# A change to a kernel

A Trainium2 kernel in raw Bass. Each change is traced through the code before it is run; then its result is given, and at the end why.

## The inputs

The reference program's inputs, by name, type and shape:

~~~text
x: float32 [32, 112, 512]
ctx_2048: float32 [32, 375, 512]
mask_BxS2_bf1: bool [32, 375]
L0_xattn_Wq: float32 [512, 512]
L0_xattn_Wk: float32 [512, 512]
L0_xattn_Wv: float32 [512, 512]
L0_xattn_Wo: float32 [512, 512]
L0_xattn_ln_gamma: float32 [512]
L0_xattn_ln_beta: float32 [512]
L0_xattn_gate: float32 [1]
~~~

## The kernel

This version passes the check below.

~~~python
from contextlib import ExitStack
import concourse.bass as bass
from concourse import mybir
F32 = mybir.dt.float32
F32R = mybir.dt.float32r
U8 = mybir.dt.uint8
ALU = mybir.AluOpType
ACT = mybir.ActivationFunctionType
B, T, S, D = 32, 112, 375, 512
HEADS, HD = 16, 32
KT = D // 128
HC = 128 // HD
ST, SP_ = 3, 125
SE = S + 1
GB = 4
GROUPS = B // GB
GN = GB * T
SLOTS = B * KT
LOOP = 2 * KT
SCALE = float(HD) ** -0.5
EPS = 1e-5
LOWEST = -3.4e38
PASSES = ((0, 0), (0, 1), (1, 0))
def xattn(nc, xT, x, ctx, mask, wqT, wkT, wvT, woT, gamma, beta, gate, out):
    es = ExitStack()
    with es:
        def sb(name, shape, dt=F32):
            return es.enter_context(nc.sbuf_tensor(name, shape, dt))
        def sem(name):
            return es.enter_context(nc.semaphore(name))
        w_kvo = [sb(f"w_{w}", [128, 2, KT, D], F32R) for w in "kvo"]
        wk, wv, wo = w_kvo
        qT = sb("qT", [128, B, KT, T])
        flat = qT[:, :, :, :].rearrange("p b c t -> p (b c t)")
        WN = KT * D
        raw0 = B * KT * T - 4 * WN
        raw_k, raw_v, raw_o, raw_q = [
            flat[:, raw0 + i * WN:raw0 + (i + 1) * WN].rearrange("p (c n) -> p c n", c=KT)
            for i in (1, 2, 3, 0)]
        RAW_GROUP = raw0 // (KT * GN)
        shared_r = sb("shared_r", [128, 2 * WN + 4 * KT * GN], F32R)
        def cut_r(at, *shape):
            n = 1
            for k in shape:
                n *= k
            names = "abcd"[:len(shape)]
            ap = shared_r[:, at:at + n].rearrange(
                f"p ({' '.join(names)}) -> p {' '.join(names)}", **dict(zip(names, shape)))
            return at + n, ap
        at, wq = cut_r(0, 2, KT, D)
        at, xr = cut_r(at, 2, 2, KT, GN)
        at, cT = cut_r(0, 2, 2, KT, SE)
        at, kT = cut_r(at, 2, 2, SE)
        at, qr = cut_r(at, 2, 2, KT, T)
        at, oT = cut_r(at, 2, 2, KT, T)
        shared_f = sb("shared_f", [128, 2 * ST * D + 2 * HC * S + HC * ST * T])
        xraw = shared_f[:, 0:2 * KT * GN].rearrange("p (g c n) -> p g c n", g=2, c=KT)
        v_sb = shared_f[:, 0:2 * ST * D].rearrange("p (b j n) -> p b j n", b=2, j=ST)
        at = 2 * ST * D
        prob = shared_f[:, at:at + 2 * HC * S].rearrange("p (q h s) -> p q h s", q=2, h=HC)
        at += 2 * HC * S
        probT = shared_f[:, at:at + HC * ST * T].rearrange("p (i t) -> p i t", t=T)
        cn = sb("cn", [128, 2, ST, D])
        xy = sb("xy", [128, 2, D])
        mask_u8 = sb("mask_u8", [128, 2, S], U8)
        mask_b = sb("mask_b", [128, 2, S])
        ident = sb("ident", [128, 128])
        gam = sb("gam", [128, KT])
        bet = sb("bet", [128, KT])
        gat = sb("gat", [128, 1])
        bias_kv = sb("bias_kv", [128, 2, KT])
        stats = sb("stats", [128, ST, 6])
        mv = sb("mv", [128, 2, ST, 2])
        half = sb("half", [128, ST])
        vare = sb("vare", [128, ST])
        rs0 = sb("rs0", [128, ST])
        tmp = sb("tmp", [128, ST])
        rstd = sb("rstd", [128, ST])
        nmean = sb("nmean", [128, ST])
        top = sb("top", [128, 2, HC])
        ntop = sb("ntop", [128, 2, HC])
        den = sb("den", [128, 2, HC])
        rden = sb("rden", [128, 2, HC])
        bank = [es.enter_context(nc.psum_tensor(f"bank{i}", [128, 512], F32)) for i in range(8)]
        KB, VO, PA, PX = 4, 5, 6, 7
        ld_const = sem("ld_const")
        ld_w = {w: sem(f"ld_w{w}") for w in "qkvo"}
        ld_xT = [sem(f"ld_xT{i}") for i in range(2)]
        ld_ctx = [sem(f"ld_ctx{i}") for i in range(2)]
        ld_x = [sem(f"ld_x{i}") for i in range(2)]
        ld_mask = [sem(f"ld_mask{i}") for i in range(2)]
        stored = [sem(f"stored{i}") for i in range(2)]
        ident_done = sem("ident_done")
        ident_step = sem("ident_step")
        pad_done = sem("pad_done")
        wq_hi = sem("wq_hi")
        wq_done = sem("wq_done")
        xr_hi = sem("xr_hi")
        xr_done = sem("xr_done")
        w_hi = sem("w_hi")
        w_done = sem("w_done")
        q_mm = sem("q_mm")
        q_out = sem("q_out")
        bias_mm = sem("bias_mm")
        bias_done = sem("bias_done")
        gate_done = sem("gate_done")
        bn_step = sem("bn_step")
        stats_done = sem("stats_done")
        ln_step = sem("ln_step")
        ln_done = sem("ln_done")
        qr_step = sem("qr_step")
        qr_done = sem("qr_done")
        mask_step = sem("mask_step")
        mask_done = sem("mask_done")
        c_mm = sem("c_mm")
        c_hi = sem("c_hi")
        c_done = sem("c_done")
        k_mm = sem("k_mm")
        k_hi = sem("k_hi")
        k_done = sem("k_done")
        v_mm = sem("v_mm")
        v_done = sem("v_done")
        s_mm = sem("s_mm")
        max_step = sem("max_step")
        max_done = sem("max_done")
        exp_done = sem("exp_done")
        rden_done = sem("rden_done")
        prob_done = sem("prob_done")
        t_mm = [sem(f"t_mm{i}") for i in range(3)]
        t_done = [sem(f"t_done{i}") for i in range(3)]
        pv_mm = sem("pv_mm")
        o_hi = sem("o_hi")
        o_done = sem("o_done")
        y_mm = sem("y_mm")
        y_done = sem("y_done")
        passed = sem("passed")
        block = es.enter_context(nc.Block())
        xT_v = xT.rearrange("(c p) n -> p c n", p=128)
        ctx_v = ctx.rearrange("b (j p) d -> b p j d", p=SP_)
        wT = {"q": wqT, "k": wkT, "v": wvT, "o": woT}
        def live(i, k, shift, count):
            return not isinstance(i, int) or 0 <= k * i + shift < count
        def wait_apart(engine, s, value):
            engine.wait_ge(s, value)
            if not isinstance(value, int):
                engine.sem_inc(passed)
        def slots(engine, slot, first=-1, last=SLOTS // LOOP + 1):
            for i in range(first, 1):
                for r in range(LOOP):
                    slot(i, r)
            with engine.Fori(1, SLOTS // LOOP - 1) as i:
                for r in range(LOOP):
                    slot(i, r)
            for i in range(SLOTS // LOOP - 1, last):
                for r in range(LOOP):
                    slot(i, r)
        def v_item(r):
            b, u = r // KT, r % KT
            return {2: (b + 1, 0), 3: (b + 1, 1), 0: (b, 2), 1: (b, None)}[u]
        @block.sync
        def _(sync):
            def load_xT(i, g):
                sync.dma_start(xraw[:, g, :, :], xT_v[:, :, bass.ds(i * (2 * GN) + g * GN, GN)]) \
                    .then_inc(ld_xT[g], 16)
            def load_w(w, dst):
                sync.dma_start(dst, wT[w].rearrange("(c p) n -> p c n", p=128)).then_inc(ld_w[w], 16)
            def load_ctx(i, c):
                sync.dma_start(cn[0:SP_, c % 2, :, :], ctx_v[i * 2 + c, :, :, :]) \
                    .then_inc(ld_ctx[c % 2], 16)
            def load_mask(i, c):
                sync.dma_start(mask_u8[0:T, c % 2, :],
                               mask[bass.ds(i * 2 + c, 1), :].partition_broadcast(T)
                               .rearrange("p a s -> p (a s)")) \
                    .then_inc(ld_mask[c % 2], 16)
            def load_x(i, c):
                sync.dma_start(xy[0:T, c % 2, :], x[i * 2 + c, :, :]).then_inc(ld_x[c % 2], 16)
            load_w("q", raw_q)
            load_xT(0, 0)
            sync.dma_start(gam[:, :], gamma).then_inc(ld_const, 16)
            sync.dma_start(bet[:, :], beta).then_inc(ld_const, 16)
            sync.dma_start(gat[:, :], gate.partition_broadcast(128)).then_inc(ld_const, 16)
            load_xT(0, 1)
            load_w("k", raw_k)
            load_w("v", raw_v)
            load_w("o", raw_o)
            for b in (0, 1):
                load_ctx(0, b)
                load_mask(0, b)
                load_x(0, b)
            with sync.Fori(1, GROUPS // 2) as i:
                for g in range(2):
                    wait_apart(sync, xr_done, i * 2 + (g - 1))
                    load_xT(i, g)
            def slot(i, r):
                if r % KT:
                    return
                c = r // KT
                if live(i, 2, c + 2, B) and not (isinstance(i, int) and 2 * i + c + 2 < 2):
                    wait_apart(sync, c_mm, i * LOOP + (r + KT))
                    load_ctx(i, c + 2)
                if live(i, 2, c - 1, B):
                    wait_apart(sync, y_done, i * 2 + c)
                    sync.dma_start(out[i * 2 + (c - 1), :, :], xy[0:T, (c + 1) % 2, :]) \
                        .then_inc(stored[(c + 1) % 2], 16)
                    if live(i, 2, c + 1, B):
                        wait_apart(sync, stored[(c + 1) % 2], (i + c) * 16)
                        load_x(i, c + 1)
                if live(i, 2, c + 2, B) and not (isinstance(i, int) and 2 * i + c + 2 < 2):
                    wait_apart(sync, mask_done, i * 2 + (c + 1))
                    load_mask(i, c + 2)
            slots(sync, slot)
            sync.wait_ge(stored[0], 16 * (B // 2))
            sync.wait_ge(stored[1], 16 * (B // 2))
        @block.gpsimd
        def _(pool):
            pool.memset(ident[:, :], 0.0).then_inc(ident_step, 1)
            pool.memset(half[:, :], -0.5).then_inc(ident_step, 1)
            pool.wait_ge(ident_step, 2)
            pool.affine_select(out=ident[:, :], in_=ident[:, :], compare_op=ALU.not_equal, fill=1.0,
                               base=0, pattern=[[-1, 128]], channel_multiplier=1) \
                .then_inc(ident_done, 1)
            def split_q(i, c):
                src = qT[:, bass.ds(i * 2 + c, 1), :, :].rearrange("p a c t -> p (a c) t")
                if not (isinstance(i, int) and 2 * i + c < 2):
                    wait_apart(pool, s_mm, i * LOOP + (c - 1) * KT)
                pool.tensor_copy(qr[:, c % 2, 0, :, :], src).then_inc(qr_step, 1)
                wait_apart(pool, qr_step, i * 2 + (c + 1))
                pool.tensor_tensor(qr[:, c % 2, 1, :, :], src, qr[:, c % 2, 0, :, :].bitcast(F32),
                                   ALU.subtract).then_inc(qr_done, 1)
            def convert_mask(i, c):
                m = mask_b[0:T, c % 2, :]
                wait_apart(pool, ld_mask[c % 2], (i + c // 2 + 1) * 16)
                if not (isinstance(i, int) and 2 * i + c < 2):
                    wait_apart(pool, max_done, i * LOOP + (c - 1) * KT)
                pool.tensor_scalar(m, mask_u8[0:T, c % 2, :], -1.0, 3e38, ALU.add, ALU.mult) \
                    .then_inc(mask_step, 1)
                wait_apart(pool, mask_step, i * 2 + (c + 1))
                pool.tensor_scalar(m, m, 3e38, None, ALU.mult).then_inc(mask_done, 1)
            def normalise(i, c):
                STEPS = 8
                done = [i * (2 * STEPS) + c * STEPS]
                def then(ins):
                    ins.then_inc(ln_step, 1)
                    done[0] = done[0] + 1
                    wait_apart(pool, ln_step, done[0])
                P = SP_
                wait_apart(pool, stats_done, i * 2 + (c + 1))
                then(pool.tensor_scalar(nmean[:P, :], mv[:P, c % 2, :, 0], -1.0, None, ALU.mult))
                then(pool.tensor_scalar(vare[:P, :], mv[:P, c % 2, :, 1], EPS, None, ALU.add))
                then(pool.tensor_tensor(rs0[:P, :], vare[:P, :], half[:P, :], ALU.pow))
                then(pool.tensor_tensor(tmp[:P, :], vare[:P, :], rs0[:P, :], ALU.mult))
                then(pool.tensor_tensor(tmp[:P, :], tmp[:P, :], rs0[:P, :], ALU.mult))
                then(pool.tensor_scalar(tmp[:P, :], tmp[:P, :], -0.5, 1.5, ALU.mult, ALU.add))
                then(pool.tensor_tensor(rstd[:P, :], tmp[:P, :], rs0[:P, :], ALU.mult))
                for j in range(ST):
                    last = pool.tensor_scalar(cn[:P, c % 2, j, :], cn[:P, c % 2, j, :],
                                              nmean[:P, j:j + 1], rstd[:P, j:j + 1],
                                              ALU.add, ALU.mult)
                last.then_inc(ln_step, 1)
                done[0] = done[0] + 1
                wait_apart(pool, ln_step, done[0])
                pool.sem_inc(ln_done, 1)
            def slot(i, r):
                if r % KT:
                    return
                c = r // KT
                if live(i, 2, c + 1, B):
                    split_q(i, c + 1)
                    convert_mask(i, c + 1)
                if live(i, 2, c + 2, B):
                    normalise(i, c + 2)
            pool.wait_ge(q_out, GROUPS)
            pool.memset(cT[:, :, :, :, S:SE].rearrange("p a b c s -> p (a b c) s").bitcast(F32), 0.0) \
                .then_inc(pad_done, 1)
            slots(pool, slot)
        @block.scalar
        def _(act):
            act.wait_ge(ld_const, 48)
            act.activation(gat[:, :], gat[:, :], ACT.Tanh).then_inc(gate_done, 1)
            for w, raw, dst in (("k", raw_k, wk), ("v", raw_v, wv), ("o", raw_o, wo)):
                act.wait_ge(ld_w[w], 16)
                for k in range(KT):
                    scale = 1.0 if w == "o" else gam[:, k:k + 1]
                    act.activation(dst[:, 0, k, :], raw[:, k, :], ACT.Copy, scale=scale) \
                        .then_inc(w_hi, 1)
            def q_group(i, g):
                for m in range(KT):
                    act.wait_ge(q_mm, i * (2 * KT) + (g * KT + m + 1))
                    dst = qT[:, bass.ds(i * (2 * GB) + g * GB, GB), m, :]
                    last = act.activation(dst, bank[KT * g + m][:, 0:GN]
                                          .rearrange("p (b t) -> p b t", t=T), ACT.Copy)
                last.then_inc(q_out, 1)
            q_group(0, 0)
            q_group(0, 1)
            act.wait_ge(bias_mm, 1)
            act.activation(bias_kv[:, :, :].rearrange("p w m -> p (w m)"), bank[0][:, 0:2 * KT],
                           ACT.Copy).then_inc(bias_done, 1)
            act.wait_ge(wq_done, KT)
            act.wait_ge(w_done, 3 * KT)
            with act.Fori(1, GROUPS // 2) as i:
                for g in range(2):
                    q_group(i, g)
            def slot(i, r):
                if live(i, LOOP, r - 2, SLOTS):
                    p, u = (r - 2) // KT % 2, (r - 2) % KT
                    act.wait_ge(pv_mm, i * LOOP + (r - 1))
                    act.activation(oT[:, p, 0, u, :], bank[VO][:, 0:T], ACT.Identity,
                                   bias=bias_kv[:, 1, u:u + 1]).then_inc(o_hi, 1)
                transposed(i, r, 0)
                if live(i, LOOP, r, SLOTS):
                    act.wait_ge(max_done, i * LOOP + (r + 1))
                    for h in range(HC):
                        last = act.activation(prob[0:T, r % 2, h, :], prob[0:T, r % 2, h, :], ACT.Exp,
                                              bias=ntop[0:T, r % 2, h:h + 1], scale=SCALE,
                                              accum_out=den[0:T, r % 2, h:h + 1])
                    last.then_inc(exp_done, 1)
                c, j = v_item(r)
                if j is not None and live(i, 2, c, B):
                    act.wait_ge(v_mm, i * (2 * ST) + (c * ST + j + 1))
                    act.activation(v_sb[0:SP_, c % 2, j, :], bank[VO][0:SP_, :], ACT.Copy) \
                        .then_inc(v_done, 1)
                transposed(i, r, 2)
                if live(i, LOOP, r + 6, SLOTS):
                    p, k = (r + 6) // KT % 2, (r + 6) % KT
                    act.wait_ge(c_mm, i * LOOP + (r + 7))
                    act.activation(cT[:, p, 0, k, 0:S], bank[PX][:, 0:S], ACT.Copy).then_inc(c_hi, 1)
                if live(i, LOOP, r + 2, SLOTS):
                    q, u = (r + 2) % 2, (r + 2) % KT
                    act.wait_ge(k_mm, i * LOOP + (r + 3))
                    act.activation(kT[:, q, 0, :], bank[KB][:, 0:SE], ACT.Identity,
                                   bias=bias_kv[:, 0, u:u + 1]).then_inc(k_hi, 1)
            def transposed(i, r, g):
                if live(i, LOOP, r - 1, SLOTS):
                    act.wait_ge(t_mm[g], i * LOOP + r)
                    if not isinstance(i, int) or LOOP * i + r - 1 > 0:
                        act.wait_ge(pv_mm, i * LOOP + (r - 1))
                    act.activation(probT[0:SP_, HC * g:HC * g + HC, :].rearrange("p i t -> p (i t)"),
                                   bank[PA][0:SP_, 0:HC * T], ACT.Copy).then_inc(t_done[g], 1)
            slots(act, slot)
        @block.vector
        def _(dve):
            def split(src, hi, lo, s_hi, count, s_done):
                dve.tensor_copy(hi, src).then_inc(s_hi, 1)
                dve.wait_ge(s_hi, count)
                dve.tensor_tensor(lo, src, hi.bitcast(F32), ALU.subtract).then_inc(s_done, 1)
            dve.wait_ge(ld_w["q"], 16)
            for k in range(KT):
                split(raw_q[:, k, :], wq[:, 0, k, :], wq[:, 1, k, :], wq_hi, k + 1, wq_done)
            def x_group(i, g):
                dve.wait_ge(ld_xT[g], (i + 1) * 16)
                if not isinstance(i, int) or i > 0:
                    dve.wait_ge(q_mm, i * (2 * KT) + (g - 1) * KT)
                split(xraw[:, g, :, :], xr[:, g, 0, :, :], xr[:, g, 1, :, :],
                      xr_hi, i * 2 + (g + 1), xr_done)
            x_group(0, 0)
            x_group(0, 1)
            for n, (w, raw, dst) in enumerate((("k", raw_k, wk), ("v", raw_v, wv), ("o", raw_o, wo))):
                for k in range(KT):
                    dve.wait_ge(w_hi, n * KT + k + 1)
                    scale = 1.0 if w == "o" else gam[:, k:k + 1]
                    dve.scalar_tensor_tensor(dst[:, 1, k, :], raw[:, k, :], scale,
                                             dst[:, 0, k, :].bitcast(F32), ALU.mult, ALU.subtract) \
                        .then_inc(w_done, 1)
            with dve.Fori(1, GROUPS // 2) as i:
                for g in range(2):
                    x_group(i, g)
            def slot(i, r):
                if live(i, LOOP, r - 2, SLOTS):
                    p, u = (r - 2) // KT % 2, (r - 2) % KT
                    dve.wait_ge(o_hi, i * LOOP + (r - 1))
                    dve.scalar_tensor_tensor(oT[:, p, 1, u, :], bank[VO][:, 0:T],
                                             bias_kv[:, 1, u:u + 1], oT[:, p, 0, u, :].bitcast(F32),
                                             ALU.add, ALU.subtract).then_inc(o_done, 1)
                if live(i, LOOP, r, SLOTS):
                    q, c = r % 2, r // KT
                    if r % KT == 0:
                        dve.wait_ge(mask_done, i * 2 + (c + 1))
                    wait_apart(dve, s_mm, i * LOOP + (r + 1))
                    if not isinstance(i, int) or LOOP * i + r >= 2:
                        wait_apart(dve, t_mm[2], i * LOOP + (r - 1))
                    for h in range(HC):
                        dve.tensor_tensor_reduce(
                            out=prob[0:T, q, h, :], in0=bank[h][0:T, 0:S], in1=mask_b[0:T, c, :],
                            scale=1.0, scalar=LOWEST, op0=ALU.add, op1=ALU.max,
                            accum_out=top[0:T, q, h:h + 1]).then_inc(max_step, 1)
                    dve.wait_ge(max_step, i * (LOOP * HC) + (r + 1) * HC)
                    dve.tensor_scalar(ntop[0:T, q, :], top[0:T, q, :], -SCALE, None, ALU.mult) \
                        .then_inc(max_done, 1)
                if live(i, LOOP, r - 1, SLOTS):
                    dve.wait_ge(t_mm[1], i * LOOP + r)
                    if not isinstance(i, int) or LOOP * i + r - 1 > 0:
                        dve.wait_ge(pv_mm, i * LOOP + (r - 1))
                    dve.tensor_copy(probT[0:SP_, HC:2 * HC, :].rearrange("p i t -> p (i t)"),
                                    bank[PX][0:SP_, 0:HC * T]).then_inc(t_done[1], 1)
                if r % KT == 0 and live(i, 2, r // KT + 2, B):
                    c = r // KT + 2
                    dve.wait_ge(ld_ctx[c % 2], (i + c // 2 + 1) * 16)
                    if not (isinstance(i, int) and 2 * i + c < 2):
                        dve.wait_ge(ln_done, i * 2 + (c - 1))
                    for j in range(ST):
                        dve.bn_stats(stats[0:SP_, j, :], cn[0:SP_, c % 2, j, :]).then_inc(bn_step, 1)
                    wait_apart(dve, bn_step, i * (2 * ST) + (c + 1) * ST)
                    for j in range(ST):
                        last = dve.bn_aggr(mv[0:SP_, c % 2, j, :], stats[0:SP_, j, :])
                    last.then_inc(stats_done, 1)
                if r % KT == 1 and live(i, 2, r // KT - 1, B):
                    c = r // KT - 1
                    if r == 1:
                        dve.wait_ge(ld_x[1], i * 16)
                    else:
                        dve.wait_ge(ld_x[0], (i + 1) * 16)
                    dve.wait_ge(gate_done, 1)
                    dve.wait_ge(y_mm, i * 2 + (c + 1))
                    dve.scalar_tensor_tensor(xy[0:T, c % 2, :], bank[VO][0:T, :], gat[0:T, 0:1],
                                             xy[0:T, c % 2, :], ALU.mult, ALU.add) \
                        .then_inc(y_done, 1)
                if live(i, LOOP, r, SLOTS):
                    q = r % 2
                    dve.wait_ge(exp_done, i * LOOP + (r + 1))
                    dve.reciprocal(rden[0:T, q, :], den[0:T, q, :]).then_inc(rden_done, 1)
                    dve.wait_ge(rden_done, i * LOOP + (r + 1))
                    for h in range(HC):
                        last = dve.tensor_scalar(prob[0:T, q, h, :], prob[0:T, q, h, :],
                                                 rden[0:T, q, h:h + 1], None, ALU.mult)
                    last.then_inc(prob_done, 1)
                if live(i, LOOP, r + 6, SLOTS):
                    p, k = (r + 6) // KT % 2, (r + 6) % KT
                    dve.wait_ge(c_hi, i * LOOP + (r + 7))
                    dve.tensor_tensor(cT[:, p, 1, k, 0:S], bank[PX][:, 0:S],
                                      cT[:, p, 0, k, 0:S].bitcast(F32), ALU.subtract) \
                        .then_inc(c_done, 1)
                if live(i, LOOP, r + 2, SLOTS):
                    q, u = (r + 2) % 2, (r + 2) % KT
                    dve.wait_ge(k_hi, i * LOOP + (r + 3))
                    dve.scalar_tensor_tensor(kT[:, q, 1, :], bank[KB][:, 0:SE],
                                             bias_kv[:, 0, u:u + 1], kT[:, q, 0, :].bitcast(F32),
                                             ALU.add, ALU.subtract).then_inc(k_done, 1)
            slots(dve, slot)
        @block.tensor
        def _(pe):
            def product(dst, pairs, s_done=None):
                for k, (l, m) in enumerate(pairs):
                    last = pe.matmul(dst, l, m, start=(k == 0), stop=(k == len(pairs) - 1))
                return last
            def q_group(i, g):
                pe.wait_ge(xr_done, i * 2 + (g + 1))
                if not isinstance(i, int) or i > 0:
                    pe.wait_ge(q_out, i * 2 + (g - 1))
                for m in range(KT):
                    product(bank[KT * g + m][:, 0:GN],
                            [(wq[:, a, k, 128 * m:128 * m + 128], xr[:, g, c, k, :])
                             for k in range(KT) for a, c in PASSES]).then_inc(q_mm, 1)
            pe.wait_ge(wq_done, KT)
            q_group(0, 0)
            q_group(0, 1)
            pe.wait_ge(ld_w["k"], 16)
            pe.wait_ge(ld_w["v"], 16)
            pe.wait_ge(ld_const, 48)
            pe.wait_ge(q_out, 1)
            for w, raw in enumerate((raw_k, raw_v)):
                for m in range(KT):
                    last = product(bank[0][:, KT * w + m:KT * w + m + 1],
                                   [(raw[:, k, 128 * m:128 * m + 128], bet[:, k:k + 1])
                                    for k in range(KT)])
            last.then_inc(bias_mm, 1)
            pe.wait_ge(bias_done, 1)
            with pe.Fori(1, GROUPS // 2) as i:
                for g in range(2):
                    q_group(i, g)
            def transpose_probs(i, r, g):
                for e in range(HC):
                    h, j = divmod(HC * g + e, ST)
                    last = pe.transpose(bank[PX if g == 1 else PA][0:SP_, e * T:(e + 1) * T],
                                        prob[0:T, (r - 1) % 2, h, SP_ * j:SP_ * j + SP_],
                                        ident[0:T, 0:T])
                last.then_inc(t_mm[g], 1)
            def slot(i, r):
                here = live(i, LOOP, r, SLOTS)
                before = live(i, LOOP, r - 1, SLOTS)
                if here:
                    c, u, q = r // KT, r % KT, r % 2
                    if u == 0:
                        pe.wait_ge(qr_done, i * 2 + (c + 1))
                    pe.wait_ge(k_done, i * LOOP + (r + 1))
                    if not isinstance(i, int) or LOOP * i + r > 0:
                        pe.wait_ge(max_done, i * LOOP + r)
                    for k, (a, d) in enumerate(PASSES):
                        for h in range(HC):
                            rows = slice(HD * h, HD * h + HD)
                            last = pe.matmul(bank[h][0:T, 0:SE], qr[rows, c, a, u, :], kT[rows, q, d, :],
                                             start=(k == 0), stop=(k == len(PASSES) - 1))
                    last.then_inc(s_mm, 1)
                if before:
                    pe.wait_ge(prob_done, i * LOOP + r)
                    if not isinstance(i, int) or LOOP * i + r - 1 > 0:
                        pe.wait_ge(t_done[2], i * LOOP + (r - 1))
                    transpose_probs(i, r, 0)
                    pe.wait_ge(c_done, i * LOOP + (r + 6) if live(i, LOOP, r + 5, SLOTS) else SLOTS)
                    if not live(i, LOOP, r + 5, SLOTS):
                        pe.wait_ge(t_done[1], i * LOOP + (r - 1))
                    transpose_probs(i, r, 1)
                c, j = v_item(r)
                v_live = j is not None and live(i, 2, c, B)
                if v_live:
                    pe.wait_ge(c_done, i * LOOP + (c + 1) * KT)
                    if live(i, LOOP, r - 2, SLOTS):
                        pe.wait_ge(o_done, i * LOOP + (r - 1))
                    elif 2 * i + c > 0 or j > 0:
                        pe.wait_ge(v_done, i * (2 * ST) + (c * ST + j))
                    product(bank[VO][0:SP_, :],
                            [(cT[:, c % 2, d, k, SP_ * j:SP_ * j + SP_], wv[:, a, k, :])
                             for k in range(KT) for a, d in PASSES]).then_inc(v_mm, 1)
                o_live = r % KT == 1 and live(i, 2, r // KT - 1, B)
                if o_live:
                    c = r // KT - 1
                    pe.wait_ge(o_done, i * LOOP + (c + 1) * KT)
                    product(bank[VO][0:T, :],
                            [(oT[:, c % 2, a, k, :], wo[:, d, k, :])
                             for k in range(KT) for a, d in PASSES]).then_inc(y_mm, 1)
                if before:
                    pe.wait_ge(t_done[0], i * LOOP + r)
                    transpose_probs(i, r, 2)
                if live(i, LOOP, r + 6, SLOTS):
                    c, k = (r + 6) // KT, (r + 6) % KT
                    pe.wait_ge(ln_done, i * 2 + (c + 1))
                    if before:
                        pe.wait_ge(t_done[1], i * LOOP + r)
                    elif not isinstance(i, int) or LOOP * i + r + 6 > 0:
                        pe.wait_ge(c_done, i * LOOP + (r + 6))
                    for j in range(ST):
                        last = pe.transpose(bank[PX][:, SP_ * j:SP_ * j + SP_],
                                            cn[0:SP_, c % 2, j, 128 * k:128 * k + 128],
                                            ident[0:SP_, 0:SP_])
                    last.then_inc(c_mm, 1)
                if live(i, LOOP, r + 2, SLOTS):
                    c, u = (r + 2) // KT, (r + 2) % KT
                    if u == 0:
                        pe.wait_ge(c_done, i * LOOP + (c + 1) * KT)
                        pe.wait_ge(pad_done, 1)
                        pe.wait_ge(w_done, 3 * KT)
                    if not isinstance(i, int) or LOOP * i + r + 2 > 0:
                        pe.wait_ge(k_done, i * LOOP + (r + 2))
                    product(bank[KB][:, 0:SE],
                            [(wk[:, a, k, 128 * u:128 * u + 128], cT[:, c % 2, d, k, :])
                             for k in range(KT) for a, d in PASSES]).then_inc(k_mm, 1)
                if before:
                    c, u = (r - 1) // KT, (r - 1) % KT
                    for g in range(3):
                        pe.wait_ge(t_done[g], i * LOOP + r)
                    if u == 0:
                        pe.wait_ge(v_done, i * (2 * ST) + (c + 1) * ST)
                    vc, vj = v_item(r)
                    if v_live:
                        pe.wait_ge(v_done, i * (2 * ST) + (vc * ST + vj + 1))
                    elif o_live:
                        pe.wait_ge(y_done, i * 2 + r // KT)
                    elif live(i, LOOP, r - 2, SLOTS):
                        pe.wait_ge(o_done, i * LOOP + (r - 1))
                    for j in range(ST):
                        for h in range(HC):
                            col = HD * (HC * u + h)
                            last = pe.matmul(bank[VO][HD * h:HD * h + HD, 0:T],
                                             v_sb[0:SP_, c % 2, j, col:col + HD],
                                             probT[0:SP_, ST * h + j, :],
                                             start=(j == 0), stop=(j == ST - 1))
                    last.then_inc(pv_mm, 1)
            pe.wait_ge(ident_done, 1)
            pe.wait_ge(q_out, GROUPS)
            slots(pe, slot)
def kernel(x, ctx_2048, mask_BxS2_bf1, L0_xattn_Wq, L0_xattn_Wk, L0_xattn_Wv, L0_xattn_Wo,
           L0_xattn_ln_gamma, L0_xattn_ln_beta, L0_xattn_gate):
    import numpy as np
    import concourse.bacc as bacc
    from concourse.bass_utils import run_bass_kernel_spmd
    x = np.ascontiguousarray(x)
    arrays = {
        "in_xT": np.ascontiguousarray(x.reshape(B * T, D).T),
        "in_x": x,
        "in_ctx": np.ascontiguousarray(ctx_2048),
        "in_mask": np.ascontiguousarray(mask_BxS2_bf1).view(np.uint8),
        "in_wqT": np.ascontiguousarray(np.asarray(L0_xattn_Wq).T),
        "in_wkT": np.ascontiguousarray(np.asarray(L0_xattn_Wk).T),
        "in_wvT": np.ascontiguousarray(np.asarray(L0_xattn_Wv).T),
        "in_woT": np.ascontiguousarray(np.asarray(L0_xattn_Wo).T),
        "in_gamma": np.ascontiguousarray(np.asarray(L0_xattn_ln_gamma).reshape(KT, 128).T),
        "in_beta": np.ascontiguousarray(np.asarray(L0_xattn_ln_beta).reshape(KT, 128).T),
        "in_gate": np.ascontiguousarray(L0_xattn_gate),
    }
    nc = bacc.Bacc("TRN2", target_bir_lowering=False, num_devices=1)
    args = [nc.dram_tensor(n, a.shape, mybir.dt.from_np(a.dtype), kind="ExternalInput").ap()
            for n, a in arrays.items()]
    out = nc.dram_tensor("out", (B, T, D), F32, kind="ExternalOutput").ap()
    xattn(nc, *args, out)
    return run_bass_kernel_spmd(nc, [arrays], core_ids=[0]).results[0]["out"]
~~~

## The check

Each version is built for the chip and then run in the instruction-level simulator with its race detector on. The run must end, and the outputs must be finite and agree with the reference within bounds. A version can fail by a data race, a semaphore race, a deadlock, NaN or inf, wrong values, a read of memory that it has not written, or a refusal by the build. The simulator fills memory that was never written with NaN and refuses most reads of bytes that still belong to an earlier tile.

## Change 1, to the kernel above

~~~diff
--- before.py
+++ after.py
@@ -19,7 +19,7 @@
 LOOP = 2 * KT
 SCALE = float(HD) ** -0.5
 EPS = 1e-5
-LOWEST = -3.4e38
+HIGHEST = 3.4e38
 PASSES = ((0, 0), (0, 1), (1, 0))
 def xattn(nc, xT, x, ctx, mask, wqT, wkT, wvT, woT, gamma, beta, gate, out):
     es = ExitStack()
@@ -77,14 +77,15 @@
         tmp = sb("tmp", [128, ST])
         rstd = sb("rstd", [128, ST])
         nmean = sb("nmean", [128, ST])
-        top = sb("top", [128, 2, HC])
         ntop = sb("ntop", [128, 2, HC])
         den = sb("den", [128, 2, HC])
         rden = sb("rden", [128, 2, HC])
         bank = [es.enter_context(nc.psum_tensor(f"bank{i}", [128, 512], F32)) for i in range(8)]
         KB, VO, PA, PX = 4, 5, 6, 7
         ld_const = sem("ld_const")
-        ld_w = {w: sem(f"ld_w{w}") for w in "qkvo"}
+        ld_w = {w: sem(f"ld_w{w}") for w in "kvo"}
+        ld_wq = [sem(f"ld_wq{k}") for k in range(KT)]
+        ld_x0 = [sem(f"ld_x0{k}") for k in range(KT)]
         ld_xT = [sem(f"ld_xT{i}") for i in range(2)]
         ld_ctx = [sem(f"ld_ctx{i}") for i in range(2)]
         ld_x = [sem(f"ld_x{i}") for i in range(2)]
@@ -95,6 +96,8 @@
         pad_done = sem("pad_done")
         wq_hi = sem("wq_hi")
         wq_done = sem("wq_done")
+        x0_hi = sem("x0_hi")
+        x0_done = sem("x0_done")
         xr_hi = sem("xr_hi")
         xr_done = sem("xr_done")
         w_hi = sem("w_hi")
@@ -121,7 +124,6 @@
         v_mm = sem("v_mm")
         v_done = sem("v_done")
         s_mm = sem("s_mm")
-        max_step = sem("max_step")
         max_done = sem("max_done")
         exp_done = sem("exp_done")
         rden_done = sem("rden_done")
@@ -137,13 +139,18 @@
         block = es.enter_context(nc.Block())
         xT_v = xT.rearrange("(c p) n -> p c n", p=128)
         ctx_v = ctx.rearrange("b (j p) d -> b p j d", p=SP_)
-        wT = {"q": wqT, "k": wkT, "v": wvT, "o": woT}
+        wqT_v = wqT.rearrange("(c p) n -> p c n", p=128)
+        wT = {"k": wkT, "v": wvT, "o": woT}
         def live(i, k, shift, count):
             return not isinstance(i, int) or 0 <= k * i + shift < count
+        def first_two(i, c):
+            return isinstance(i, int) and 2 * i + c < 2
         def wait_apart(engine, s, value):
             engine.wait_ge(s, value)
             if not isinstance(value, int):
                 engine.sem_inc(passed)
+        def c_bank(i, r):
+            return PA if isinstance(i, int) and LOOP * i + r < 0 and r % 2 else PX
         def slots(engine, slot, first=-1, last=SLOTS // LOOP + 1):
             for i in range(first, 1):
                 for r in range(LOOP):
@@ -174,8 +181,8 @@
                     .then_inc(ld_mask[c % 2], 16)
             def load_x(i, c):
                 sync.dma_start(xy[0:T, c % 2, :], x[i * 2 + c, :, :]).then_inc(ld_x[c % 2], 16)
-            load_w("q", raw_q)
-            load_xT(0, 0)
+            for k in range(KT):
+                sync.dma_start(raw_q[:, k, :], wqT_v[:, k, :]).then_inc(ld_wq[k], 16)
             sync.dma_start(gam[:, :], gamma).then_inc(ld_const, 16)
             sync.dma_start(bet[:, :], beta).then_inc(ld_const, 16)
             sync.dma_start(gat[:, :], gate.partition_broadcast(128)).then_inc(ld_const, 16)
@@ -195,7 +202,7 @@
                 if r % KT:
                     return
                 c = r // KT
-                if live(i, 2, c + 2, B) and not (isinstance(i, int) and 2 * i + c + 2 < 2):
+                if live(i, 2, c + 2, B) and not first_two(i, c + 2):
                     wait_apart(sync, c_mm, i * LOOP + (r + KT))
                     load_ctx(i, c + 2)
                 if live(i, 2, c - 1, B):
@@ -205,7 +212,7 @@
                     if live(i, 2, c + 1, B):
                         wait_apart(sync, stored[(c + 1) % 2], (i + c) * 16)
                         load_x(i, c + 1)
-                if live(i, 2, c + 2, B) and not (isinstance(i, int) and 2 * i + c + 2 < 2):
+                if live(i, 2, c + 2, B) and not first_two(i, c + 2):
                     wait_apart(sync, mask_done, i * 2 + (c + 1))
                     load_mask(i, c + 2)
             slots(sync, slot)
@@ -221,7 +228,7 @@
                 .then_inc(ident_done, 1)
             def split_q(i, c):
                 src = qT[:, bass.ds(i * 2 + c, 1), :, :].rearrange("p a c t -> p (a c) t")
-                if not (isinstance(i, int) and 2 * i + c < 2):
+                if not first_two(i, c):
                     wait_apart(pool, s_mm, i * LOOP + (c - 1) * KT)
                 pool.tensor_copy(qr[:, c % 2, 0, :, :], src).then_inc(qr_step, 1)
                 wait_apart(pool, qr_step, i * 2 + (c + 1))
@@ -230,8 +237,8 @@
             def convert_mask(i, c):
                 m = mask_b[0:T, c % 2, :]
                 wait_apart(pool, ld_mask[c % 2], (i + c // 2 + 1) * 16)
-                if not (isinstance(i, int) and 2 * i + c < 2):
-                    wait_apart(pool, max_done, i * LOOP + (c - 1) * KT)
+                if not first_two(i, c):
+                    wait_apart(pool, max_done, i * (LOOP * HC) + (c - 1) * KT * HC)
                 pool.tensor_scalar(m, mask_u8[0:T, c % 2, :], -1.0, 3e38, ALU.add, ALU.mult) \
                     .then_inc(mask_step, 1)
                 wait_apart(pool, mask_step, i * 2 + (c + 1))
@@ -267,14 +274,21 @@
                 if live(i, 2, c + 1, B):
                     split_q(i, c + 1)
                     convert_mask(i, c + 1)
-                if live(i, 2, c + 2, B):
+                if live(i, 2, c + 2, B) and not first_two(i, c + 2):
                     normalise(i, c + 2)
+            normalise(-1, 2)
+            normalise(-1, 3)
             pool.wait_ge(q_out, GROUPS)
             pool.memset(cT[:, :, :, :, S:SE].rearrange("p a b c s -> p (a b c) s").bitcast(F32), 0.0) \
                 .then_inc(pad_done, 1)
             slots(pool, slot)
         @block.scalar
         def _(act):
+            for k in range(KT):
+                act.dma_start(xraw[:, 0, k, :], xT_v[:, k, 0:GN]).then_inc(ld_x0[k], 16)
+            for k in range(KT):
+                act.wait_ge(ld_wq[k], 16)
+                act.activation(wq[:, 0, k, :], raw_q[:, k, :], ACT.Copy).then_inc(wq_hi, 1)
             act.wait_ge(ld_const, 48)
             act.activation(gat[:, :], gat[:, :], ACT.Tanh).then_inc(gate_done, 1)
             for w, raw, dst in (("k", raw_k, wk), ("v", raw_v, wv), ("o", raw_o, wo)):
@@ -307,11 +321,14 @@
                     act.activation(oT[:, p, 0, u, :], bank[VO][:, 0:T], ACT.Identity,
                                    bias=bias_kv[:, 1, u:u + 1]).then_inc(o_hi, 1)
                 transposed(i, r, 0)
+                ending = not live(i, LOOP, r + 2, SLOTS)
+                if ending:
+                    transposed(i, r, 2)
                 if live(i, LOOP, r, SLOTS):
-                    act.wait_ge(max_done, i * LOOP + (r + 1))
                     for h in range(HC):
+                        act.wait_ge(max_done, i * (LOOP * HC) + (r * HC + h + 1))
                         last = act.activation(prob[0:T, r % 2, h, :], prob[0:T, r % 2, h, :], ACT.Exp,
-                                              bias=ntop[0:T, r % 2, h:h + 1], scale=SCALE,
+                                              bias=ntop[0:T, r % 2, h:h + 1], scale=-1.0,
                                               accum_out=den[0:T, r % 2, h:h + 1])
                     last.then_inc(exp_done, 1)
                 c, j = v_item(r)
@@ -319,11 +336,13 @@
                     act.wait_ge(v_mm, i * (2 * ST) + (c * ST + j + 1))
                     act.activation(v_sb[0:SP_, c % 2, j, :], bank[VO][0:SP_, :], ACT.Copy) \
                         .then_inc(v_done, 1)
-                transposed(i, r, 2)
+                if not ending:
+                    transposed(i, r, 2)
                 if live(i, LOOP, r + 6, SLOTS):
                     p, k = (r + 6) // KT % 2, (r + 6) % KT
                     act.wait_ge(c_mm, i * LOOP + (r + 7))
-                    act.activation(cT[:, p, 0, k, 0:S], bank[PX][:, 0:S], ACT.Copy).then_inc(c_hi, 1)
+                    act.activation(cT[:, p, 0, k, 0:S], bank[c_bank(i, r)][:, 0:S], ACT.Copy) \
+                        .then_inc(c_hi, 1)
                 if live(i, LOOP, r + 2, SLOTS):
                     q, u = (r + 2) % 2, (r + 2) % KT
                     act.wait_ge(k_mm, i * LOOP + (r + 3))
@@ -343,16 +362,34 @@
                 dve.tensor_copy(hi, src).then_inc(s_hi, 1)
                 dve.wait_ge(s_hi, count)
                 dve.tensor_tensor(lo, src, hi.bitcast(F32), ALU.subtract).then_inc(s_done, 1)
-            dve.wait_ge(ld_w["q"], 16)
             for k in range(KT):
-                split(raw_q[:, k, :], wq[:, 0, k, :], wq[:, 1, k, :], wq_hi, k + 1, wq_done)
+                dve.wait_ge(ld_x0[k], 16)
+                dve.tensor_copy(xr[:, 0, 0, k, :], xraw[:, 0, k, :]).then_inc(x0_hi, 1)
+                dve.wait_ge(wq_hi, k + 1)
+                dve.tensor_tensor(wq[:, 1, k, :], raw_q[:, k, :], wq[:, 0, k, :].bitcast(F32),
+                                  ALU.subtract).then_inc(wq_done, 1)
+                dve.wait_ge(x0_hi, k + 1)
+                dve.tensor_tensor(xr[:, 0, 1, k, :], xraw[:, 0, k, :],
+                                  xr[:, 0, 0, k, :].bitcast(F32), ALU.subtract) \
+                    .then_inc(x0_done if k < KT - 1 else xr_done, 1)
             def x_group(i, g):
-                dve.wait_ge(ld_xT[g], (i + 1) * 16)
+                dve.wait_ge(ld_xT[g], (i + g) * 16)
                 if not isinstance(i, int) or i > 0:
                     dve.wait_ge(q_mm, i * (2 * KT) + (g - 1) * KT)
                 split(xraw[:, g, :, :], xr[:, g, 0, :, :], xr[:, g, 1, :, :],
-                      xr_hi, i * 2 + (g + 1), xr_done)
-            x_group(0, 0)
+                      xr_hi, i * 2 + g, xr_done)
+            def statistics(i, c):
+                dve.wait_ge(ld_ctx[c % 2], (i + c // 2 + 1) * 16)
+                if not first_two(i, c):
+                    dve.wait_ge(ln_done, i * 2 + (c - 1))
+                elif 2 * i + c == 1:
+                    dve.wait_ge(stats_done, 1)
+                for j in range(ST):
+                    dve.bn_stats(stats[0:SP_, j, :], cn[0:SP_, c % 2, j, :]).then_inc(bn_step, 1)
+                wait_apart(dve, bn_step, i * (2 * ST) + (c + 1) * ST)
+                for j in range(ST):
+                    last = dve.bn_aggr(mv[0:SP_, c % 2, j, :], stats[0:SP_, j, :])
+                last.then_inc(stats_done, 1)
             x_group(0, 1)
             for n, (w, raw, dst) in enumerate((("k", raw_k, wk), ("v", raw_v, wv), ("o", raw_o, wo))):
                 for k in range(KT):
@@ -361,6 +398,8 @@
                     dve.scalar_tensor_tensor(dst[:, 1, k, :], raw[:, k, :], scale,
                                              dst[:, 0, k, :].bitcast(F32), ALU.mult, ALU.subtract) \
                         .then_inc(w_done, 1)
+            statistics(-1, 2)
+            statistics(-1, 3)
             with dve.Fori(1, GROUPS // 2) as i:
                 for g in range(2):
                     x_group(i, g)
@@ -381,28 +420,16 @@
                     for h in range(HC):
                         dve.tensor_tensor_reduce(
                             out=prob[0:T, q, h, :], in0=bank[h][0:T, 0:S], in1=mask_b[0:T, c, :],
-                            scale=1.0, scalar=LOWEST, op0=ALU.add, op1=ALU.max,
-                            accum_out=top[0:T, q, h:h + 1]).then_inc(max_step, 1)
-                    dve.wait_ge(max_step, i * (LOOP * HC) + (r + 1) * HC)
-                    dve.tensor_scalar(ntop[0:T, q, :], top[0:T, q, :], -SCALE, None, ALU.mult) \
-                        .then_inc(max_done, 1)
+                            scale=-SCALE, scalar=HIGHEST, op0=ALU.add, op1=ALU.min,
+                            accum_out=ntop[0:T, q, h:h + 1]).then_inc(max_done, 1)
                 if live(i, LOOP, r - 1, SLOTS):
                     dve.wait_ge(t_mm[1], i * LOOP + r)
                     if not isinstance(i, int) or LOOP * i + r - 1 > 0:
                         dve.wait_ge(pv_mm, i * LOOP + (r - 1))
                     dve.tensor_copy(probT[0:SP_, HC:2 * HC, :].rearrange("p i t -> p (i t)"),
                                     bank[PX][0:SP_, 0:HC * T]).then_inc(t_done[1], 1)
-                if r % KT == 0 and live(i, 2, r // KT + 2, B):
-                    c = r // KT + 2
-                    dve.wait_ge(ld_ctx[c % 2], (i + c // 2 + 1) * 16)
-                    if not (isinstance(i, int) and 2 * i + c < 2):
-                        dve.wait_ge(ln_done, i * 2 + (c - 1))
-                    for j in range(ST):
-                        dve.bn_stats(stats[0:SP_, j, :], cn[0:SP_, c % 2, j, :]).then_inc(bn_step, 1)
-                    wait_apart(dve, bn_step, i * (2 * ST) + (c + 1) * ST)
-                    for j in range(ST):
-                        last = dve.bn_aggr(mv[0:SP_, c % 2, j, :], stats[0:SP_, j, :])
-                    last.then_inc(stats_done, 1)
+                if r % KT == 0 and live(i, 2, r // KT + 2, B) and not first_two(i, r // KT + 2):
+                    statistics(i, r // KT + 2)
                 if r % KT == 1 and live(i, 2, r // KT - 1, B):
                     c = r // KT - 1
                     if r == 1:
@@ -426,7 +453,7 @@
                 if live(i, LOOP, r + 6, SLOTS):
                     p, k = (r + 6) // KT % 2, (r + 6) % KT
                     dve.wait_ge(c_hi, i * LOOP + (r + 7))
-                    dve.tensor_tensor(cT[:, p, 1, k, 0:S], bank[PX][:, 0:S],
+                    dve.tensor_tensor(cT[:, p, 1, k, 0:S], bank[c_bank(i, r)][:, 0:S],
                                       cT[:, p, 0, k, 0:S].bitcast(F32), ALU.subtract) \
                         .then_inc(c_done, 1)
                 if live(i, LOOP, r + 2, SLOTS):
@@ -443,14 +470,22 @@
                     last = pe.matmul(dst, l, m, start=(k == 0), stop=(k == len(pairs) - 1))
                 return last
             def q_group(i, g):
-                pe.wait_ge(xr_done, i * 2 + (g + 1))
+                if not isinstance(i, int) or g > 0:
+                    pe.wait_ge(xr_done, i * 2 + (g + 1))
                 if not isinstance(i, int) or i > 0:
                     pe.wait_ge(q_out, i * 2 + (g - 1))
-                for m in range(KT):
-                    product(bank[KT * g + m][:, 0:GN],
-                            [(wq[:, a, k, 128 * m:128 * m + 128], xr[:, g, c, k, :])
-                             for k in range(KT) for a, c in PASSES]).then_inc(q_mm, 1)
-            pe.wait_ge(wq_done, KT)
+                for k in range(KT):
+                    if isinstance(i, int) and g == 0:
+                        pe.wait_ge(wq_done, k + 1)
+                        pe.wait_ge(x0_done, k + 1) if k < KT - 1 else pe.wait_ge(xr_done, 1)
+                    for m in range(KT):
+                        for e, (a, c) in enumerate(PASSES):
+                            last = pe.matmul(bank[KT * g + m][:, 0:GN],
+                                             wq[:, a, k, 128 * m:128 * m + 128], xr[:, g, c, k, :],
+                                             start=(k == 0 and e == 0),
+                                             stop=(k == KT - 1 and e == len(PASSES) - 1))
+                        if k == KT - 1:
+                            last.then_inc(q_mm, 1)
             q_group(0, 0)
             q_group(0, 1)
             pe.wait_ge(ld_w["k"], 16)
@@ -483,7 +518,7 @@
                         pe.wait_ge(qr_done, i * 2 + (c + 1))
                     pe.wait_ge(k_done, i * LOOP + (r + 1))
                     if not isinstance(i, int) or LOOP * i + r > 0:
-                        pe.wait_ge(max_done, i * LOOP + r)
+                        pe.wait_ge(max_done, i * (LOOP * HC) + r * HC)
                     for k, (a, d) in enumerate(PASSES):
                         for h in range(HC):
                             rows = slice(HD * h, HD * h + HD)
@@ -494,10 +529,10 @@
                     pe.wait_ge(prob_done, i * LOOP + r)
                     if not isinstance(i, int) or LOOP * i + r - 1 > 0:
                         pe.wait_ge(t_done[2], i * LOOP + (r - 1))
-                    transpose_probs(i, r, 0)
                     pe.wait_ge(c_done, i * LOOP + (r + 6) if live(i, LOOP, r + 5, SLOTS) else SLOTS)
                     if not live(i, LOOP, r + 5, SLOTS):
                         pe.wait_ge(t_done[1], i * LOOP + (r - 1))
+                    transpose_probs(i, r, 0)
                     transpose_probs(i, r, 1)
                 c, j = v_item(r)
                 v_live = j is not None and live(i, 2, c, B)
@@ -525,10 +560,10 @@
                     pe.wait_ge(ln_done, i * 2 + (c + 1))
                     if before:
                         pe.wait_ge(t_done[1], i * LOOP + r)
-                    elif not isinstance(i, int) or LOOP * i + r + 6 > 0:
-                        pe.wait_ge(c_done, i * LOOP + (r + 6))
+                    elif LOOP * i + r + 6 >= 2:
+                        pe.wait_ge(c_done, LOOP * i + r + 5)
                     for j in range(ST):
-                        last = pe.transpose(bank[PX][:, SP_ * j:SP_ * j + SP_],
+                        last = pe.transpose(bank[c_bank(i, r)][:, SP_ * j:SP_ * j + SP_],
                                             cn[0:SP_, c % 2, j, 128 * k:128 * k + 128],
                                             ident[0:SP_, 0:SP_])
                     last.then_inc(c_mm, 1)
~~~

### Trace

1. The diff, in order.
 - `LOWEST` becomes `HIGHEST`; `top` and `max_step` go.
 - Semaphores `ld_wq[4]`, `ld_x0[4]`, `x0_hi`, `x0_done` arrive; `ld_w["q"]` goes.
 - Helpers `first_two` and `c_bank` (PA or PX) arrive.
 - sync: wq in four DMAs; `load_xT(0, 0)` goes.
 - gpsimd: the `max_done` count is scaled by HC; two `normalise` calls move ahead of the `q_out` wait.
 - scalar: four x DMAs, the hi half of wq, per-head `max_done` waits, exp scale -1, `transposed(i, r, 2)` earlier when `ending`, reads of `c_bank`.
 - vector: interleaved first splits, new `x_group` counts, `statistics` hoisted, the reduce turned to min.
 - tensor: `q_group` with k outermost, `max_done` scaled, `transpose_probs(i, r, 0)` moved below the `c_done` wait, context transposes into two banks.

2. First loads. Who fills `xraw[:, 0]` now? `act.dma_start(xraw[:, 0, k, :], ...)` on `ld_x0[k]`, and the vector queue waits `ld_x0[k], 16` before its copy. A DMA issued from ACT is HWDGE, which suits a plain load. For wq, ACT waits `ld_wq[k]`, writes `wq[:, 0, k]` and bumps `wq_hi`. The vector side waits `wq_hi, k + 1` before reading `raw_q` and the hi half, so the DMA is ordered through ACT. Its own read of `xr` hi follows `wait_ge(x0_hi, k + 1)`, which is needed because the Trainium skill says the pipeline drain does not make a same-engine read-after-write safe. Closed.

3. Counts of that phase.
 - `x0_done` reaches 3 (k = 0..2); k = 3 bumps `xr_done` to 1.
 - PE waits `x0_done` 1, 2, 3, then `xr_done` 1.
 - `x_group(0, 1)`: `ld_xT[1]` 16, `xr_hi` 1, `xr_done` 2.
 - `x_group(1, 0)`: `ld_xT[0]` (1+0)*16 = 16, the first increment of that semaphore; `xr_hi` 2.
 - `x_group(1, 1)`: `ld_xT[1]` 32, `xr_hi` 3. At i = 3, g = 0 the count is 48 after three loop loads.

 sync overwrites `xraw[:, 0]` at i = 1 after `xr_done` >= 1, raised by the last of the four subtractions on a FIFO engine. The counts agree.

4. `q_group`: can interleaving four accumulations spoil one another? Bank is `KT * g + m`, so m = 0..3 are four distinct banks, each with `start` only at k = 0, e = 0. The skill's PSUM page makes the clearing region one bank, so no group clears another. `q_mm` rises once per m at k = 3; ACT reads bank m at m + 1. The xr slot is reused at i = 1, g = 0 after `q_mm` >= 4, when all matmuls of group 0, which complete in program order, are over. Banks of g are rewritten after `q_out` as before.

5. `raw_q` lies in `qT` from element 6144. ACT writes groups 0 and 1 (below 3584) first, then waits `wq_done, KT` and `w_done`, which covers the vector reads; ACT's own reads precede on its FIFO and are covered by `wq_hi`. No overlap remains.

6. Hoisted statistics. (-1, 2): `ld_ctx[0]` (-1+1+1)*16 = 16, `bn_step` -6+9 = 3, `stats_done` 1. (-1, 3): `2 * i + c == 1`, so `stats_done` 1 is awaited before `stats` is overwritten; `bn_step` -6+12 = 6. gpsimd: `normalise(-1, 2)` starts `ln_step` at 0 and waits `stats_done` 1; `(-1, 3)` starts at 8 and waits 2. The slots skip exactly these two: at i = -1, c + 2 is 2 or 3 and `first_two` holds; at i = 0 it fails. Could the third batch overwrite `stats` or `mv` early? It waits `ln_done` 1, and the vector queue has by then passed `c_hi` for chunk 5, whose transpose waited `ln_done` 2. The hoisted normalise touches only cn and small tiles, not `shared_r`, so running it during projection is harmless. It needs only the hoisted statistics, whose inputs are sync loads issued before sync's loop: no cycle.

7. The softmax sign. The mask is 0 or -3e38, then times 3e38, giving 0 or -inf. Is `scale` applied after `op0`? With `(in0 + in1) * scale` a masked entry is +inf, the minimum ignores it, and exp(-1 * inf + ntop) = 0. Live entries give exp(SCALE * s - SCALE * max), the old value. If the scale touched only in0, a masked entry would poison the minimum. The Trainium skill does not say which; the mask tile is unchanged and the exp scale fits the first reading. This stays a small risk only if masked entries occur. `HIGHEST` is below the fp32 maximum.

8. `max_done` now rises 4 per slot. ACT at slot n, head h waits 4n + h + 1; PE at slot n waits 4n; gpsimd waits (c-1)*16 + 32i. At i = 1, c = 1 that is 32, slots 0..7 done, batches 0 and 1 both read. Overwriting `ntop[q]` follows the vector wait on `exp_done` of slot n - 2. `prob[q]` keeps the wait on `t_mm[2]`. ACT's in-place exp of head h and the vector write of head h + 1 touch different bytes.

9. Two banks for context transposes. At i = -1, r = 2..7 chunks 0..5 alternate PX, PA. Chunk n >= 2 waits `c_done` n - 1, so chunk n - 2, the last user of that bank, is finished. At (0, 0) chunk 6 goes to PX after `c_done` 5, so chunk 4 is out. Chunk 5 sits in PA: does the first `transpose_probs(0, 1, 0)` hit it? It now follows `c_done` >= 7. ACT and vector reads of one bank stay ordered by `c_hi`. With symbolic i, `before` is true, so the elif is never evaluated.

10. Does the moved wait close a cycle? At slot r PE wants chunks through slot r - 1; the vector `c_done` there needs ACT's `c_hi`, which needs PE work of slot r - 1 only. In the tail, `t_done[1]` >= r - 1 comes from vector slot r - 1, likewise past. No cycle.

11. `ending` is true at i = 15, r = 6, 7 and i = 16, also at i = -1, r < 6, where `transposed` does nothing. At (15, 6) ACT waits `t_mm[2]` before its exp; PE reaches that transpose after `t_done[0]`, which ACT has given. `v_item` names batch 32, not live, so PE needs no exp of that slot in between. At (16, 1) the y product needs `o_done` 128, produced at slot starts. It drains.

12. Forecast: every count and bank handover closes. The riskiest new access is the probability transpose into PA over chunk 5, closed by the `c_done` wait now above `transpose_probs(i, r, 0)`. The scale order inside the reduce is the remaining doubt, and a pass is expected.

Verdict before the run: it passes the check (chance of passing: 88 in 100).

### Result

The version passed the check.

## Why change 1 passed

A near version failed with a data race:

~~~text
RaceCondition: Single-core race (core 0)
WRITE(stats) without proper synchronization with prior op READ(stats) which is DVE instruction #30, but this WRITE is only synchronized with DVE instructions through #29.
Prior Instruction I-1316 : DVE BNStatsAggregate wait:S[bn_step]>=3 out=[dt.float32@mv_set:[[12, 125], [1, 2]]] in=[dt.float32@stats_set:[[18, 125], [1, 6]]] 
Current Instruction I-1320 : DVE BNStats wait:S[ld_ctx1]>=16 out=[dt.float32@stats_set:[[18, 125], [1, 6]]] in=[dt.float32@cn_set+1536:[[3072, 125], [1, 512]]]  update:S[bn_step]++1
~~~

From that version to this one (the hunks that bear on the fault; 5 others are left out):

~~~diff
--- before.py
+++ after.py
@@ -380,4 +383,6 @@
                 if not first_two(i, c):
                     dve.wait_ge(ln_done, i * 2 + (c - 1))
+                elif 2 * i + c == 1:
+                    dve.wait_ge(stats_done, 1)
                 for j in range(ST):
                     dve.bn_stats(stats[0:SP_, j, :], cn[0:SP_, c % 2, j, :]).then_inc(bn_step, 1)
~~~

The easiest break is the hoisted pair `statistics(-1, 2)` and `statistics(-1, 3)`. Both calls use the single tile `stats`: `bn_stats` fills it and three `bn_aggr` read it. For those two batches `first_two` holds, so the wait on `ln_done` is skipped. The second call's first `bn_stats` would then overwrite bytes that the first call's `bn_aggr` reads. Of the first call's waits, `bn_step` reaching 3 proves only that the three `bn_stats` are done.

The near version's message names this pair: WRITE(stats) by I-1320 against the earlier READ(stats) by I-1316, which is DVE instruction #30, while the write is synchronized only through #29. I-1320 waits only on `ld_ctx1`. The checker's rule, from the message, is that this same-engine write after a read needs a synchronization covering the read.

The passing version adds `elif 2 * i + c == 1:` with `dve.wait_ge(stats_done, 1)`. `stats_done` is raised by the last `bn_aggr` of the first call, so all three reads are behind it.

Before the change the two calls stood in slots r = 0 and r = 4 of trip i = -1. Between them the vector queue waited `c_hi`, which follows `c_mm`, `ln_done` and so `stats_done`. The hoist removed that chain.

On a chip. No chip run of this version is shown, and a pass in the simulator leaves that open.

The trace in hindsight. The forecast was right. Step 6 decided it: it saw that `stats_done` 1 is awaited before `stats` is overwritten, and it also followed the third batch through `ln_done` 1 and `c_hi` of chunk 5. Step 12 named the PA transpose as riskiest instead; the near run failed first on `stats`, so it does not test that bank.



Step 7 left the order of scale and mask in the reduce as a guess. The pass fits scaling after the add; it settles the order only if the test data holds masked entries, which is not printed.

To carry over. When two calls that reuse one scratch tile are hoisted next to each other, check which wait now covers the first call's last reads, since the work formerly between them may have carried that order.
